# A change to a kernel

A Trainium2 kernel in raw Bass. Each change is traced through the code before it is run; then its result is given, and at the end why.

## The inputs

From the reference program:

~~~python
kernel_name = 'mk_metaformer_d1_conv_nhwc128_321da1'
~~~

The reference program's inputs, by name, type and shape:

~~~text
x: float32 [16, 128, 128, 128]
L0_conv_wq: float32 [128, 128]
L0_conv_bq: float32 [128]
L0_conv_wk: float32 [128, 128]
L0_conv_bk: float32 [128]
L0_conv_wv: float32 [128, 128]
L0_conv_bv: float32 [128]
L0_conv_wo: float32 [128, 128]
L0_conv_bo: float32 [128]
L0_conv_gamma: float32 [128]
L0_conv_beta: float32 [128]
L0_ffn_gate_w: float32 [64, 128]
L0_ffn_gate_b: float32 [64]
L0_ffn_weight1: float32 [64, 129, 512]
L0_ffn_weight2: float32 [64, 513, 128]
~~~

## The kernel

This version passes the check below. Parts that the changes do not touch are left out, as marked.

~~~python
from contextlib import ExitStack
import concourse.bass as bass
from concourse import mybir
F32 = mybir.dt.float32
U32 = mybir.dt.uint32
ALU = mybir.AluOpType
ACT = mybir.ActivationFunctionType
AX = mybir.AxisListType.X
P = 128
W = 128
TI = 4
NI = P // TI
IC = 4
NK = NI // IC
TC = TI * IC
CW = TC * W
IW = TI * W
XR = 4
NO = 3
HEADS = 8
E = 64
K = 8
EPS_C, EPS_O, EPS_T = 1e-6, 1e-5, 1e-5
SI = 8
NS = NI // SI
SW = SI * TI // 2 * P
HID = 512
HC = HID // P
L_LOAD, L_BNA, L_RA, L_NMU, L_U, L_TRU, L_UT, L_GRAM = 0, 5, 10, 12, 14, 16, 17, 18
S_G, S_A1, S_ATT, S_WP, S_MT = 51, 52, 53, 55, 56
L_MY, L_BNO, L_RO, L_Y, L_BETA, L_ACC = 57, 59, 60, 62, 63, 67
L_BNZ, L_STORE, L_RZ, L_ZN = 71, 71, 75, 76
L_TRZ, L_ZT, L_LOG, L_LTE = 77, 78, 79, 80
L_MAX, L_MAXI, L_EXP = 89, 91, 92
S_CROSS, S_TOP, S_TEXP, S_FIN = 121, 122, 123, 124
S_PART = 575
Q = 4
EQN = E // Q
NG = E // 4
SLOTS = NG + 7
SHARED = NI + 18
Z_ACT = 14 * NI + 4
def program(nc, x, wq, bq, wk, bk, wv, wo, gamma, beta, gate_w, gate_b, w1, w2, out):
    NB = x.shape[0]
    HW = x.shape[2] * x.shape[3]
    SCALE = float(HW) ** -0.5
    LAST = NB + 3
    assert LAST * NI > S_FIN + (NB - 1) * NI and S_PART > S_FIN + 1 + (NB - 2) * NI
    x_v = x.rearrange("b c h w -> c b (h w)")
    out_v = out.rearrange("b c h w -> c b (h w)")
    rows_v = out.rearrange("b c h w -> (b c h) w")
    with ExitStack() as ctx:
        def sb(name, shape, dt=F32):
            return ctx.enter_context(nc.sbuf_tensor(name, shape, dt))
        def bank(name):
            return ctx.enter_context(nc.psum_tensor(name, [P, 512], F32))
        def sem(name):
            return ctx.enter_context(nc.semaphore(name))
        U = sb("U", [P, 2, NK, CW])
        xa = sb("xa", [P, XR, CW])
        UT = sb("UT", [P, 3, IW])
        zT = sb("zT", [P, 3, IW])
        zn = sb("zn", [P, 2, IW])
        LTS = sb("LTS", [P, 2, SW])
        ident = sb("ident", [P, P])
        pick = sb("pick", [P, 2, P])
        gam = sb("gam", [P, W])
        bet = sb("bet", [P, W])
        mask = sb("mask", [P, P])
        wvn = sb("wvn", [P, P])
        wT = sb("wT", [P, 3, P])
# ... lines 72 to 84 left out
        MT = sb("MT", [P, 2, P])
# ... lines 86 to 89 left out
        CD = sb("CD", [P, 2, 2 * NS * K + NS])
        CI = sb("CI", [P, 2, NS * K], U32)
        NM = sb("NM", [P, 2, NS])
        soff = sb("soff", [P, NS * K])
        XV = sb("XV", [P, 2, NS * K]); XS = sb("XS", [P, 2, NS])
# ... lines 95 to 101 left out
        def over(view, *dims, at, dt=F32, parts=P):
# ... lines 103 to 106 left out
            at[0] += n
            assert at[0] <= view.shape[1], (at, view.shape)
            if dt is not F32:
                v = v.bitcast(dt)
            if len(dims) == 2:
                return v.rearrange("p (a b) -> p a b", a=dims[0])
            if len(dims) == 3:
                return v.rearrange("p (a b c) -> p a b c", a=dims[0], b=dims[1])
            return v
        wring = U[:, 0, :, :].rearrange("p k n -> p (k n)").rearrange("p (e n) -> p e n", e=EQN)
        R = xa[:, :, :].rearrange("p a n -> p (a n)").rearrange("p (q n w) -> p q n w", q=Q, w=W)
        half, at_h = U[:, 1, :, :].rearrange("p k n -> p (k n)"), [0]
        EQ = over(half, 2, NB, P, at=at_h)
        C = over(half, Q, 4 * W, at=at_h)
        V = over(half, 2, 4 * W, at=at_h)
# ... lines 122 to 124 left out
        OT = over(half, 2, NB, P, at=at_h)
# ... lines 126 to 128 left out
        FW = over(half, 2, NB, EQN, at=at_h)
        PT = over(half, 2, EQN, NB, at=at_h)
# ... lines 131 to 136 left out
        TQ = over(small, Q, NB, 2, at=at_s)
        rowf = over(small, Q, NB, at=at_s)
        idx = over(small, Q, NB, at=at_s, dt=U32); idxs = over(small, Q, NB, at=at_s, dt=U32)
        nfirst = over(small, Q, NB, at=at_s)
        vR = over(small, 2, NB, at=at_s); sR = over(small, 2, NB, at=at_s)
        rR = over(small, 2, NB, at=at_s); wvb = over(small, 2, NB, at=at_s)
        last_z, at_z = zn[:, :, :].rearrange("p a n -> p (a n)"), [0]
        before = over(last_z, P, at=at_z); CT = over(last_z, P, at=at_z, parts=E)
# ... lines 145 to 148 left out
        O = [bank(f"O{i}") for i in range(NO)]
        s_const = sem("s_const"); s_iota = sem("s_iota"); s_eps = sem("s_eps"); s_setup = sem("s_setup"); s_wtp = sem("s_wtp"); s_wtc = sem("s_wtc")
        s_x = [sem(f"s_x{i}") for i in range(XR)]
        s_acc = [sem(f"s_acc{i}") for i in range(2 * NK)]
        s_store = [sem(f"s_store{i}") for i in range(2 * NK)]
        s_setup_dve = sem("s_setup_dve")
        names = ("a_bn a_ln a_rstd a_nmu u_ready tru ut_ready gram g_copied a1 a1s att att_s "
# ... lines 156 to 158 left out
        S = {n: sem("s_" + n) for n in names}
        s_tail = sem("s_tail"); s_prep = sem("s_prep"); s_bias = sem("s_bias")
        s_rows = [[sem(f"s_rows{q}_{h}") for h in range(2)] for q in range(Q)]
        s_sc = [sem(f"s_sc{i}") for i in range(4)]
        s_w = [sem(f"s_w{i}") for i in range(4)]
        tnames = ("sel part cut code rowf idx codt codc row eq fst nf idxs rbn rvar rln rr wv cen fw pmm p_done "
                  "h ge trh ht o ou tro ott xt v cmm c").split()
        R_ = {n: sem("r_" + n) for n in tnames}
        def val(b):
            c, it = b
            return c if it is None else it * 2 + c
        def cnt(b, per, extra):
            c, it = b
            base = c * per + extra
            return base if it is None else it * (2 * per) + base
        def item(b, t, lag, per=1):
            c, it = b
            off, i = divmod(t - lag, NI)
            if it is None and not 0 <= c + off < NB:
                return None
            return ((c + off, it), i // per) if i % per == 0 else None
        def pair_of(b, t, lag):
            r = item(b, t, lag)
            return (r[0], r[1] // 2) if r and r[1] % 2 == 1 else None
        def once(b, t, step):
            return b[0] * NI + t == step
        def wait(eng, s, value):
            if not (isinstance(value, int) and value <= 0):
                eng.wait_ge(s, value)
        def dma_uses(b, extra=0):
            c, it = b
            base = 16 * (c // 2 + 1 + extra)
            return base if it is None else it * 16 + base
        def shared(a, i):
            return 2 if a[0] * NI + i < SHARED else 0
        def wait_u(eng, a, i):
            eng.wait_ge(S["u_ready"], cnt(a, NI, i + 1))
            wait(eng, S["u_pool"], min(cnt(a, NI, i + 1), SHARED))
        def on_act(a, i):
            return a[0] * NI + i >= Z_ACT and i % 4 != 3
        def wait_zn(eng, a, i):
            n = cnt(a, NI, i + 1)
            m = max(n - Z_ACT, 0)
            m -= m // 4
            wait(eng, S["zn"], n - m)
            wait(eng, S["zn_act"], m)
        def bodies(eng, body):
            for c in range(LAST):
                body((c, None))
        def chunk(b, k):
            return U[:, b[0] % 2, k, :]
        def utile(b, i, j):
            o = (i % IC) * IW + j * W
            return U[:, b[0] % 2, i // IC, o:o + W]
        def pair(ap, n):
            return ap[:, 2 * n * W:(2 * n + 2) * W].rearrange("p (h w) -> p w h", h=2)
        NCONST = 16 * 11
        block = ctx.enter_context(nc.Block())
        @block.sync
        def _(sp):
            for i, w in enumerate((wq, wk, wo)):
                sp.dma_start(nat[:, i, :], w).then_inc(s_const, 16)
            sp.dma_start(wvn[:, :], wv).then_inc(s_const, 16)
# ... lines 222 to 228 left out
            def body(b):
                for t in range(NI):
                    if r := item(b, t, L_LOAD, IC):
                        a, k = r
                        wait(sp, S["u_ready"], cnt(a, NI, IC * (k - XR + 1)))
                        wait(sp, S["u_pool"], min(cnt(a, NI, IC * (k - XR + 1)), SHARED))
                        bv = val(a)
                        sp.dma_start(xa[:, k % XR:k % XR + 1, :],
                                     x_v[:, bass.ds(bv, 1), k * CW:(k + 1) * CW]).then_inc(s_x[k % XR], 16)
                    if r := item(b, t, L_STORE, IC):
                        a, k = r
                        n = a[0] % 2 * NK + k
                        wait(sp, s_acc[n], dma_uses(a))
                        bv = val(a)
                        sp.dma_start(out_v[:, bass.ds(bv, 1), k * CW:(k + 1) * CW],
                                     U[:, a[0] % 2, k:k + 1, :]).then_inc(s_store[n], 16)
            bodies(sp, body)
            def weights(e):
                slot = e % EQN
                if e >= EQN:
                    sp.wait_ge(R_["o"], (e - EQN) // 4 + 1)
                sp.dma_start(wring[:, slot:slot + 1, 0:HID], w1v[0:W, e:e + 1, :]).then_inc(s_w[slot // 4], 16)
                sp.dma_start(wring[:, slot, HID:2 * HID].rearrange("p (a c o) -> p a c o", a=1, c=HC),
                             w2v[:, e:e + 1, :, :]).then_inc(s_w[slot // 4], 16)
            wait_zn(sp, (NB - 2, None), NI - 1)
            for k in range(NK):
                sp.wait_ge(s_store[k], 16 * (NB // 2))
            for e in range(EQN):
                weights(e)
            wait_zn(sp, (NB - 1, None), NI - 1)
            for k in range(NK):
                sp.wait_ge(s_store[NK + k], 16 * (NB // 2))
            sp.dma_start(b1s, w1[:, W, :]).then_inc(s_bias, 16)
            sp.dma_start(b2s, w2[:, HID, :]).then_inc(s_bias, 16)
# ... lines 263 to 267 left out
        def _(pool):
            gp = nc.gpsimd
            gp.memset(ident[:, :], 0.0).then_inc(s_iota, 1)
            gp.memset(mask[:, :], 0.0).then_inc(s_iota, 1)
            gp.memset(pick[:, :, :], 0.0).then_inc(s_iota, 1)
            for n, e in enumerate((EPS_C, EPS_O, EPS_T)):
                gp.memset(eps[:, n:n + 1], e).then_inc(s_eps, 1)
            pool.wait_ge(s_iota, 3)
            gp.affine_select(out=ident[:, :], in_=ident[:, :], compare_op=ALU.not_equal, fill=1.0, base=0,
                             pattern=[[-1, P]], channel_multiplier=1).then_inc(s_iota, 1)
            hd = P // HEADS
            mv = mask[:, :].rearrange("p (h d) -> p h d", d=hd)
            gp.affine_select(out=mv, in_=mv, compare_op=ALU.is_ge, fill=-1e30, base=0,
                             pattern=[[-hd, HEADS], [0, hd]], channel_multiplier=1).then_inc(s_iota, 1)
            for g in range(2):
                pv = pick[:, g, :].rearrange("p (r e) -> p r e", r=2)
                gp.affine_select(out=pv, in_=pv, compare_op=ALU.not_equal, fill=1.0, base=-g * E,
                                 pattern=[[0, 2], [-1, E]], channel_multiplier=1).then_inc(s_iota, 1)
            pool.wait_ge(s_iota, 7)
            gp.affine_select(out=mv, in_=mv, compare_op=ALU.is_ge, fill=-1e30, base=hd - 1,
                             pattern=[[hd, HEADS], [0, hd]], channel_multiplier=-1).then_inc(s_iota, 1)
            for g in range(2):
                pool.wait_ge(s_iota, 8 + g)
                gp.iota(soff[g * E:(g + 1) * E, :].rearrange("p (s k) -> p s k", k=K),
                        pattern=[[SW, NS], [0, K]], base=g * NS * SW, channel_multiplier=0,
                        allow_small_or_imprecise_dtypes=True).then_inc(s_iota, 1)
            pool.wait_ge(s_iota, 10)
            gp.iota(pos[:, :], pattern=[[1, 2 * NS * K]], base=0, channel_multiplier=0,
                    allow_small_or_imprecise_dtypes=True).then_inc(s_iota, 1)
            gp.iota(boff[:, :], pattern=[[HW, NB]], base=0, channel_multiplier=0,
                    allow_small_or_imprecise_dtypes=True).then_inc(s_prep, 1)
            pool.wait_ge(s_const, NCONST)
            bet_b = bet[:, :].unsqueeze(1).to_broadcast([P, TI, W])
            def rows(a, i):
                o = i % IC * IW
                return chunk(a, i // IC)[:, o:o + IW].rearrange("p (h w) -> p h w", w=W)
            def body(b):
                for t in range(NI):
                    if r := item(b, t, L_NMU, IC):
                        a, k = r
                        pool.wait_ge(S["a_rstd"], cnt(a, NK, k + 1))
                        wait(pool, S["u_ready"], cnt(a, NI, IC * (k - 1)))
                        wait(pool, S["u_pool"], min(cnt(a, NI, IC * (k - 1)), SHARED))
                        gp.tensor_tensor(nA[:, k % 2, :], stA[:, k % 2, :, 1], rA[:, k % 2, :], ALU.mult).then_inc(S["a_nmu"], 1)
                        pool.wait_ge(S["a_nmu"], cnt(a, 2 * NK, 2 * k + 1))
                        gp.tensor_scalar(nA[:, k % 2, :], nA[:, k % 2, :], -1.0, None, ALU.mult).then_inc(S["a_nmu"], 1)
                    if (r := item(b, t, L_U)) and shared(*r):
                        a, i = r
                        k = i // IC
                        pool.wait_ge(S["a_nmu"], cnt(a, 2 * NK, 2 * k + 2))
                        for j in range(TI - shared(a, i), TI):
                            h = i % IC * TI + j
                            last = gp.tensor_scalar(utile(a, i, j), xa[:, k % XR, h * W:(h + 1) * W], rA[:, k % 2, h:h + 1],
                                                    nA[:, k % 2, h:h + 1], ALU.mult, ALU.add)
                        last.then_inc(S["u_pool"], 1)
                    if r := item(b, t, L_BETA):
                        a, i = r
                        pool.wait_ge(S["y"], cnt(a, NI, i + 1))
                        gp.tensor_tensor(rows(a, i), rows(a, i), bet_b, ALU.add).then_inc(S["gb"], 1)
                    if r := item(b, t, L_Y):
                        a, i = r
                        pool.wait_ge(S["scaled"], cnt(a, NI, i + 1))
                        pool.wait_ge(S["o_r"], cnt(a, NI // 2, i // 2 + 1))
                        gp.tensor_tensor(rows(a, i), rows(a, i),
                                         rO[:, i // 2 % 2, i % 2 * TI:(i % 2 + 1) * TI].unsqueeze(2).to_broadcast([P, TI, W]),
                                         ALU.mult).then_inc(S["y"], 1)
                    if r := item(b, t, L_ACC, IC):
                        a, k = r
                        pool.wait_ge(S["gb"], cnt(a, NI, IC * k + IC))
                        bv = val(a)
                        gp.dma_start(U[:, a[0] % 2, k:k + 1, :],
                                     x_v[:, bass.ds(bv, 1), k * CW:(k + 1) * CW],
                                     accum_op=ALU.add).then_inc(s_acc[a[0] % 2 * NK + k], 16)
                    if (r := item(b, t, L_ZN)) and not on_act(*r):
                        a, i = r
                        k = i // IC
                        pool.wait_ge(S["z_r"], cnt(a, NK, k + 1))
                        wait(pool, S["trz"], cnt(a, NI, i - 1))
                        gp.tensor_tensor(zn[:, i % 2, :].rearrange("p (h w) -> p h w", w=W), rows(a, i),
                                         rZ[:, k % 2, i % IC * TI:(i % IC + 1) * TI].unsqueeze(2).to_broadcast([P, TI, W]),
                                         ALU.mult).then_inc(S["zn"], 1)
            bodies(pool, body)
            pool.wait_ge(S["trz"], NB * NI)
            gp.memset(before, 1.0).then_inc(s_prep, 1)
            pool.wait_ge(s_prep, 2)
            gp.affine_select(out=before, in_=before, compare_op=ALU.is_gt, fill=0.0,
                             base=0, pattern=[[-1, P]], channel_multiplier=1).then_inc(s_prep, 1)
            for q in range(Q):
                for n in range(NB):
                    if q == 0 and n in (0, NB - 1):
                        pool.wait_ge(R_["idx"], 1 if n == 0 else 2)
                        for k in range(2 * NK):
                            pool.wait_ge(s_store[k], 16 * (NB // 2 - (k >= NK and n == 0)))
                    gp.indirect_dma_start(out=R[:, q, n, :], out_offset=None, in_=rows_v,
                                          in_offset=bass.IndirectOffsetOnAxis(ap=idx[:, q, n:n + 1], axis=0),
                                          ).then_inc(s_rows[q][n // 8], 16)
            for q in range(Q):
                for h in range(2):
                    pool.wait_ge(s_rows[q][h], 128)
            for u in range(NG):
                q, g = divmod(u, 4)
                pool.wait_ge(R_["c"], u + 1)
                pool.wait_ge(R_["idxs"], u + 1)
                wait(pool, s_sc[g], 64 * q)
                for i in range(4):
                    n = 4 * g + i
                    gp.indirect_dma_start(out=rows_v,
                                          out_offset=bass.IndirectOffsetOnAxis(ap=idxs[:, q, n:n + 1], axis=0),
                                          in_=C[:, g, i * W:(i + 1) * W], in_offset=None,
                                          bounds_check=NB * P * P - 1, oob_is_err=False,
                                          compute_op=ALU.add).then_inc(s_sc[g], 16)
        @block.scalar
        def _(act):
            sc = nc.scalar
            sc.preload_act_table_set("natural_log_exp_and_others")
            act.wait_ge(s_eps, 3)
            def body(b):
                for t in range(NI):
                    if r := item(b, t, L_UT):
# ... lines 387 to 411 left out
                    if r := item(b, t, L_RA, IC):
                        a, k = r
                        act.wait_ge(S["a_bn"], cnt(a, NI, IC * k + IC))
                        wait(act, S["a_rstd"], cnt(a, NK, k))
                        sc.activation(sA[:, :], stA[:, k % 2, :, 2], ACT.Ln, scale=1.0 / W, bias=eps[:, 0:1]).then_inc(S["a_ln"], 1)
                        act.wait_ge(S["a_ln"], cnt(a, NK, k + 1))
                        wait(act, S["a_nmu"], cnt(a, 2 * NK, 2 * (k - 1)))
                        wait(act, S["u_pool"], min(cnt(a, NI, IC * (k - 1)), SHARED))
                        sc.activation(rA[:, k % 2, :], sA[:, :], ACT.Exp, scale=-0.5).then_inc(S["a_rstd"], 1)
                    if r := item(b, t, L_U):
                        a, i = r
                        k = i // IC
                        act.wait_ge(S["a_nmu"], cnt(a, 2 * NK, 2 * k + 2))
                        wait(act, S["zn"], cnt(a, NI, i + 1 - 2 * NI))
                        wait(act, s_store[a[0] % 2 * NK + k], dma_uses(a, -1))
                        for j in range(TI - shared(a, i)):
                            h = i % IC * TI + j
# ... lines 429 to 431 left out
                    if r := item(b, t, L_RZ, IC):
                        a, k = r
                        act.wait_ge(S["z_bn"], cnt(a, NI, IC * k + IC))
                        sc.activation(sZ[:, :], stZ[:, k % 2, :, 2], ACT.Ln, scale=1.0 / W, bias=eps[:, 2:3]).then_inc(S["z_ln"], 1)
                        act.wait_ge(S["z_ln"], cnt(a, NK, k + 1))
                        if not (a[0] == 0 and k < 2):
                            wait_zn(act, a if k else (a[0] - 1, None), IC * (k - 1) - 1 if k else NI - IC - 1)
                        sc.activation(rZ[:, k % 2, :], sZ[:, :], ACT.Exp, scale=-0.5).then_inc(S["z_r"], 1)
                    if (r := item(b, t, L_ZN)) and on_act(*r):
                        a, i = r
                        k = i // IC
                        act.wait_ge(S["z_r"], cnt(a, NK, k + 1))
                        wait(act, S["trz"], cnt(a, NI, i - 1))
                        o = i % IC * IW
# ... lines 446 to 468 left out
                    if (r := item(b, t, S_TEXP, NI)):
# ... lines 470 to 472 left out
                        sc.activation(eL[:, :, :], XV[:, :, 0:NS * K:K], ACT.Exp, bias=ng[:, 0:1]).then_inc(S["texp"], 1)
                    if (r := item(b, t, S_FIN + 1, NI)):
                        a, _ = r
                        act.wait_ge(S["rsum"], cnt(a, 1, 1))
                        sc.activation(T8[:, a[0], 0:K], e8[:, :], ACT.Identity, scale=sm[:, 1:2]).then_inc(S["tv"], 1)
            bodies(act, body)
            def scales(q):
                act.wait_ge(R_["rvar"], q + 1)
                sc.activation(sR[:, q % 2, :], vR[:, q % 2, :], ACT.Ln).then_inc(R_["rln"], 1)
                act.wait_ge(R_["rln"], q + 1)
                wait(act, R_["wv"], q - 1)
                sc.activation(rR[:, q % 2, :], sR[:, q % 2, :], ACT.Exp, scale=-0.5).then_inc(R_["rr"], 1)
            def pooled(q):
                act.wait_ge(R_["pmm"], q + 1)
                wait(act, R_["h"], 4 * (q - 1))
                sc.activation(PT[:, q % 2, :, :].rearrange("p e n -> p n e"),
                              T0[:, 0:NB * EQN].rearrange("p (n e) -> p n e", e=EQN), ACT.Copy).then_inc(R_["p_done"], 1)
            scales(0)
            for t in range(SLOTS):
                if t < NG and t % 4 == 0:
                    pooled(t // 4)
                if t < NG:
# ... lines 495 to 497 left out
                if 0 <= t - 2 < NG:
                    g = t - 2
                    act.wait_ge(R_["o"], g + 1)
                    wait(act, R_["tro"], g - 1)
                    sc.activation(OUTs[:, g % 2, :], O[2][:, 0:W], ACT.Copy).then_inc(R_["ou"], 1)
                if t < NG and t % 4 == 2 and t // 4 + 1 < Q:
                    scales(t // 4 + 1)
                if 0 <= t - 7 < NG:
                    u = t - 7
                    act.wait_ge(R_["cmm"], u + 1)
                    wait(act, s_sc[u % 4], 64 * (u // 4))
                    sc.activation(C[:, u % 4, :], MB[:, :], ACT.Copy).then_inc(R_["c"], 1)
        @block.tensor
        def _(pe):
            te = nc.tensor
            pe.wait_ge(s_iota, 7)
            pe.wait_ge(s_const, NCONST)
            for n in range(3):
                last = te.transpose(T0[:, n * P:(n + 1) * P], nat[:, n, :], ident[:, :])
            last.then_inc(s_wtp, 1)
            pe.wait_ge(s_setup, 1)
            te.transpose(MB[:, 0:E], gwn[:, 1, :], ident[0:E, 0:E]).then_inc(s_wtp, 1)
            pe.wait_ge(s_wtc, 2)
            def spread(n0, n1):
                pe.wait_ge(S["tv"], n1)
                if n0 == 0:
                    pe.wait_ge(S["ut_ready"], NB * NI)
                    pe.wait_ge(R_["sel"], 1)
                else:
                    pe.wait_ge(R_["cut"], 1)
                m = (n1 - n0) * 2 * K
                for j in range(Q):
                    last = te.matmul((G, T0)[j // 2][:, j % 2 * m:(j % 2 + 1) * m],
                                     sel[:, j, :],
                                     T8[0:E, n0:n1, :].rearrange("p n k -> p (n k)"), start=True, stop=True)
                last.then_inc(R_["part"], 1)
            def product(a, i):
                if i == 0:
                    pe.wait_ge(S["mt_ready"], cnt(a, 1, 1))
                wait(pe, S["scaled"], cnt(a, NI, i - NO + 1 if i >= NO else (-1, 0, -2)[i]))
                o = i % IC * IW
                te.matmul(O[i % NO][:, :], MT[:, a[0] % 2, :], chunk(a, i // IC)[:, o:o + IW],
                          start=True, stop=True).then_inc(S["my"], 1)
            def body(b):
                for t in range(NI):
                    if (r := item(b, t, S_CROSS, NI)):
                        a, _ = r
                        pe.wait_ge(S["cand"], cnt(a, NS, NS))
                        pe.wait_ge(S["seg_exp"], cnt(a, NS, NS))
                        c, it = a
                        pe.wait_ge(S["mt_ready"], cnt(a, 1, 3 if it is not None else min(3, NB - c)))
                        n = 2 * NS * K + NS
                        for g in range(2):
# ... lines 551 to 580 left out
                        wait_u(pe, a, i)
                        wait(pe, S["ut_ready"], cnt(a, NI, i))
                        for j in range(TI):
                            last = te.transpose(T0[:, j * W:(j + 1) * W], utile(a, i, j), ident[:, :])
                        last.then_inc(S["tru"], 1)
                    if r := item(b, t, L_TRZ):
                        a, i = r
                        wait_zn(pe, a, i)
                        wait(pe, S["zt_ready"], cnt(a, NI, i))
                        for j in range(TI):
                            last = te.transpose(T1[:, j * W:(j + 1) * W], zn[:, i % 2, j * W:(j + 1) * W], ident[:, :])
                        last.then_inc(S["trz"], 1)
                    if r := item(b, t, L_MY):
                        product(*r)
                    if r := item(b, t, L_GRAM):
                        a, i = r
                        pe.wait_ge(S["ut_ready"], cnt(a, NI, i + 1))
                        if i == 0:
                            wait(pe, S["g_copied"], cnt(a, 1, 0))
                        for j in range(TI):
                            v = UT[:, (a[0] * NI + i) % 3, j * W:(j + 1) * W]
                            last = te.matmul(G[:, 0:P], v, v, start=(i == 0 and j == 0), stop=(i == NI - 1 and j == TI - 1))
                        last.then_inc(S["gram"], 1)
                    if once(b, t, S_PART):
                        spread(0, NB - 1)
            bodies(pe, body)
            spread(NB - 1, NB)
            pe.wait_ge(R_["cut"], 2)
            te.transpose(G[0:E, 0:P], TQ[:, :, :, 1].rearrange("p q n -> p (q n)"), ident[:, :]).then_inc(R_["codt"], 1)
            def pooling(q):
                pe.wait_ge(R_["fw"], q + 1)
                wait(pe, R_["p_done"], q)
                for n in range(NB):
                    last = te.matmul(T0[:, n * EQN:(n + 1) * EQN], R[:, q, n, :], FW[:, q % 2, n, :], start=True, stop=True)
                last.then_inc(R_["pmm"], 1)
            def biases(out, g, b):
                for i in range(4):
                    te.matmul(out[32 * i:32 * i + 32, :], ident[0:E, 4 * g + i:4 * g + i + 1].to_broadcast([E, 32]), b,
                              start=True, stop=False)
            def layer1(g):
                q = g // 4
                if g % 4 == 0:
                    pe.wait_ge(R_["p_done"], q + 1)
                wait(pe, R_["ge"], g - 1)
                biases(O[g % 2], g, b1s)
                pe.wait_ge(s_w[g % 4], 128 * (q + 1))
                for i in range(4):
                    e = 4 * g + i
                    last = te.matmul(O[g % 2][32 * i:32 * i + NB, :], PT[:, q % 2, e % EQN, :], wring[:, e % EQN, 0:HID],
                                     start=False, stop=True)
                last.then_inc(R_["h"], 1)
            def turn1(g):
                pe.wait_ge(R_["ge"], g + 1)
                wait(pe, R_["ht"], g)
                for c in range(HC):
                    last = te.transpose(T1[:, c * P:(c + 1) * P], Hs[:, g % 2, c * P:(c + 1) * P], ident[:, :])
                last.then_inc(R_["trh"], 1)
            def layer2(g):
                pe.wait_ge(R_["ht"], g + 1)
                wait(pe, R_["ott"], g)
                biases(O[2][:, 0:W], g, b2s)
                for c in range(HC):
                    for i in range(4):
                        e = (4 * g + i) % EQN
                        last = te.matmul(O[2][32 * i:32 * i + NB, 0:W], HTs[:, g % 2, c * P + 32 * i:c * P + 32 * i + NB],
                                         wring[:, e, HID + c * W:HID + (c + 1) * W], start=False, stop=(c == HC - 1))
                last.then_inc(R_["o"], 1)
            def turn2(g):
                pe.wait_ge(R_["ou"], g + 1)
                te.transpose(O[2][:, W:W + P], OUTs[:, g % 2, :], ident[:, :]).then_inc(R_["tro"], 1)
            def codes(u):
                if u == 0:
                    pe.wait_ge(R_["codc"], 1)
                wait(pe, R_["eq"], u)
                q, g = divmod(u, 4)
                for i in range(4):
                    r = q * NB + 4 * g + i
                    last = te.matmul(G[:, i * P:(i + 1) * P], ident[0:E, r:r + 1].to_broadcast([E, P]), CT, start=True, stop=True)
                last.then_inc(R_["row"], 1)
            def outputs(u):
                q, g = divmod(u, 4)
                pe.wait_ge(R_["ott"], 4 * q + 4)
                wait(pe, R_["v"], u)
                for i in range(4):
                    last = te.transpose(LT[:, i * W:(i + 1) * W],
                                        OT[:, q % 2, 4 * g + i, :], ident[:, :])
                last.then_inc(R_["xt"], 1)
            def combine(u):
                q, g = divmod(u, 4)
                pe.wait_ge(R_["v"], u + 1)
                wait(pe, R_["c"], u)
                for i in range(4):
                    last = te.matmul(MB[:, i * W:(i + 1) * W], EQ[:, q % 2, 4 * g + i, :], V[:, u % 2, i * W:(i + 1) * W],
                                     start=True, stop=True)
                last.then_inc(R_["cmm"], 1)
            pe.wait_ge(s_bias, 32)
            for t in range(SLOTS):
                if t < NG and t % 4 == 0:
                    pooling(t // 4)
                if t < NG:
# ... lines 681 to 690 left out
                    layer2(t - 2)
                if 0 <= t - 7 < NG:
                    combine(t - 7)
        @block.vector
        def _(dve):
            ve = nc.vector
            dve.wait_ge(s_const, NCONST)
            chain = [0]
            def link(ins):
                chain[0] += 1
                ins.then_inc(s_setup_dve, 1)
                dve.wait_ge(s_setup_dve, chain[0])
            link(ve.tensor_scalar(hbk[:, :], hbk[:, :], float(HW), None, ALU.mult))
            link(ve.tensor_reduce(gws[:, 0:1], gwn[:, 0, :], AX, ALU.add))
            link(ve.tensor_scalar(gws[:, 1:2], gws[:, 0:1], 1.0 / W, None, ALU.mult))
            ve.tensor_scalar(gwn[:, 1, :], gwn[:, 0, :], gws[:, 1:2], None, ALU.subtract).then_inc(s_setup, 1)
            dve.wait_ge(s_wtp, 1)
            ve.tensor_copy(wT[:, :, :], T0[:, 0:3 * P].rearrange("p (n f) -> p n f", n=3)).then_inc(s_wtc, 1)
            dve.wait_ge(s_wtp, 2)
            ve.tensor_copy(gwT[:, :], MB[:, 0:E]).then_inc(s_wtc, 1)
            dve.wait_ge(s_iota, 11)
            ve.tensor_reduce(mask8[:, :], ident[:, :].rearrange("p (k e) -> p k e", e=EQN), AX, ALU.add)
            ve.tensor_reduce(fold[:, :], ident[:, :].rearrange("p (k e) -> p e k", e=EQN), AX, ALU.add)
            def places(n0, n1):
                u = 1 if n0 == 0 else 2
                m, c = n1 - n0, 6 * (u - 1)
                dve.wait_ge(R_["part"], u)
                dve.wait_ge(S["crossed"], n1)
                tmp = [v[:, 0:4 * m * K].rearrange("p (x k) -> p x k", k=K) for v in (picked, more)]
                for h in range(2):
                    ve.tensor_tensor(tmp[h], (G, T0)[h][:, 0:2 * m * 2 * K].rearrange("p (x k) -> p x k", k=K),
                                     mask8[:, :].unsqueeze(1).to_broadcast([P, 2 * m * 2, K]), ALU.mult).then_inc(R_["code"], 1)
                dve.wait_ge(R_["code"], c + 2)
                for h in range(2):
                    last = ve.tensor_reduce(TQ[:, 2 * h:2 * h + 2, n0:n1, :],
                                            tmp[h].rearrange("p (q n v) k -> p q n v k", q=2, v=2),
                                            AX, ALU.add)
                last.then_inc(R_["cut"], 1)
                dve.wait_ge(R_["cut"], u)
                f, w = slice(n0, n1), slice(0, Q * m)
                ve.tensor_copy(cu[:, 0, w].rearrange("p (q n) -> p q n", q=Q), TQ[:, :, f, 1]).then_inc(R_["code"], 1)
                dve.wait_ge(R_["code"], c + 3)
                ve.tensor_scalar(cu[:, 1, w], cu[:, 0, w], P - 1, 7, ALU.bitwise_and, ALU.logical_shift_left)
                ve.tensor_scalar(cu[:, 2, w], cu[:, 0, w], 6, 15 * 8, ALU.logical_shift_right, ALU.bitwise_and)
                ve.tensor_scalar(cu[:, 3, w], cu[:, 0, w], 11, 4, ALU.logical_shift_right, ALU.bitwise_and)
                ve.tensor_scalar(cu[:, 4, w], cu[:, 0, w], 7, 3, ALU.logical_shift_right, ALU.bitwise_and).then_inc(R_["code"], 1)
                dve.wait_ge(R_["code"], c + 4)
                ve.tensor_tensor(cu[:, 1, w], cu[:, 1, w], cu[:, 2, w], ALU.add)
                ve.tensor_tensor(cu[:, 3, w], cu[:, 3, w], cu[:, 4, w], ALU.add).then_inc(R_["code"], 1)
                dve.wait_ge(R_["code"], c + 5)
                ve.tensor_tensor(tokf[:, w], cu[:, 1, w], cu[:, 3, w], ALU.add).then_inc(R_["code"], 1)
                dve.wait_ge(R_["code"], c + 6)
                dve.wait_ge(s_prep, 1)
                ve.tensor_tensor(rowf[:, :, f], tokf[:, w].rearrange("p (q n) -> p q n", q=Q), boff[:, f].unsqueeze(1).to_broadcast([P, Q, m]),
                                 ALU.add).then_inc(R_["rowf"], 1)
                dve.wait_ge(R_["rowf"], u)
                ve.tensor_copy(idx[:, :, f], rowf[:, :, f]).then_inc(R_["idx"], 1)
            def body(b):
                for t in range(NI):
# ... lines 750 to 761 left out
                    if r := item(b, t, L_BNA):
                        a, i = r
                        k = i // IC
                        if i % IC == 0:
                            c, it = a
                            base = 16 * (2 * c + k // XR + 1)
                            dve.wait_ge(s_x[k % XR], base if it is None else it * 64 + base)
                            wait(dve, S["a_nmu"], cnt(a, 2 * NK, 2 * (k - 1)))
                        for n in range(TI // 2):
                            j = i % IC * TI + 2 * n
# ... lines 772 to 777 left out
                    if (r := item(b, t, S_TOP, NI)):
# ... lines 779 to 786 left out
                        dve.sem_inc(S["tick"], 1)
                        ve.max(tv[:, :], xv).then_inc(S["t0"], 1)
                        dve.wait_ge(S["t0"], cnt(a, 3, 1))
                        ve.tensor_scalar(ng[:, :], tv[:, 0:1], -1.0, None, ALU.mult).then_inc(S["t1"], 1)
                        dve.sem_inc(S["tick"], 1)
                        ve.max_index(tp[:, :], tv[:, :], xv).then_inc(S["t0"], 1)
# ... lines 793 to 809 left out
                    if (r := item(b, t, S_ATT, NI)):
# ... lines 811 to 813 left out
                        dve.wait_ge(S["att_s"], cnt(a, 1, 1))
                        ve.tensor_reduce(mx[:, 0:1], At[:, :], AX, ALU.max, negate=True).then_inc(S["nmx"], 1)
                    if (r := item(b, t, S_ATT + 1, NI)):
                        a, _ = r
# ... lines 818 to 823 left out
                    if (r := item(b, t, S_MT, NI)):
                        a, _ = r
                        dve.wait_ge(S["mt"], cnt(a, 1, 1))
                        ve.tensor_copy(MT[:, a[0] % 2, :], MB[:, 0:P]).then_inc(S["mt_ready"], 1)
                    if (r := item(b, t, S_FIN, NI)):
                        a, _ = r
                        dve.wait_ge(S["texp"], cnt(a, 1, 1))
# ... lines 831 to 836 left out
                    if r := item(b, t, L_BNZ):
                        a, i = r
                        k = i // IC
                        if i % IC == 0:
                            dve.wait_ge(s_acc[a[0] % 2 * NK + k], dma_uses(a))
                            wait(dve, S["z_ln"], cnt(a, NK, k - 1))
                        for n in range(TI // 2):
                            j = i % IC * TI + 2 * n
                            last = ve.bn_stats(stZ[:, k % 2, j:j + 2, :].rearrange("p n s -> p (n s)"), pair(chunk(a, k), j // 2))
                        last.then_inc(S["z_bn"], 1)
                    if r := item(b, t, L_MAX, SI):
                        a, s = r
                        q = a[0] % 2
                        dve.wait_ge(S["lt_done"], cnt(a, NI // 2, (SI * s + SI) // 2))
                        if s == 0:
                            wait(dve, S["cross"], cnt(a, 1, -1))
                        dve.sem_inc(S["tick"], 1)
                        ve.max(CD[:, q, s * K:(s + 1) * K], LTS[:, s % 2, :]).then_inc(S["seg_v"], 1)
                    if (r := item(b, t, L_MAXI, SI)):
                        a, s = r
                        q = a[0] % 2
                        dve.wait_ge(S["seg_v"], cnt(a, NS, s + 1))
                        dve.sem_inc(S["tick"], 1)
                        ve.max_index(CI[:, q, s * K:(s + 1) * K], CD[:, q, s * K:(s + 1) * K], LTS[:, s % 2, :]).then_inc(S["seg_i"], 1)
                        ve.tensor_scalar(NM[:, q, s:s + 1], CD[:, q, s * K:s * K + 1], -1.0, None, ALU.mult).then_inc(S["seg_nm"], 1)
                    if once(b, t, S_PART - 1):
                        dve.wait_ge(S["gram"], NB * NI)
                        ve.tensor_copy(sel.rearrange("p q (k e) -> p q k e", e=EQN),
                                       ident[0:E, 0:E].rearrange("p (q e) -> p q e", e=EQN).unsqueeze(2).to_broadcast([E, Q, K, EQN])
                                       ).then_inc(R_["sel"], 1)
                    if once(b, t, S_PART + 2):
                        places(0, NB - 1)
            bodies(dve, body)
            places(NB - 1, NB)
            dve.wait_ge(R_["codt"], 1)
            dve.wait_ge(S["trz"], NB * NI)
            ve.tensor_copy(CT, G[0:E, 0:P]).then_inc(R_["codc"], 1)
            def prepare(q):
                p = q % 2
                for h in range(2):
                    dve.wait_ge(s_rows[q][h], 128)
                    for m in range(4):
                        n = 8 * h + 2 * m
                        last = ve.bn_stats(stR[:, p, n:n + 2, :].rearrange("p n s -> p (n s)"),
                                           R[:, q, n:n + 2, :].rearrange("p h w -> p w h"))
                last.then_inc(R_["rbn"], 1)
                dve.wait_ge(R_["rbn"], q + 1)
                wait(dve, R_["rln"], q - 1)
                ve.tensor_scalar(vR[:, p, :], stR[:, p, :, 2], 1.0 / W, EPS_T, ALU.mult, ALU.add).then_inc(R_["rvar"], 1)
                ve.tensor_tensor(R[:, q, :, :], R[:, q, :, :], stR[:, p, :, 1].unsqueeze(2).to_broadcast([P, NB, W]),
                                 ALU.subtract).then_inc(R_["cen"], 1)
                dve.wait_ge(R_["rr"], q + 1)
                ve.tensor_tensor(wvb[:, p, :], TQ[:, q, :, 0], rR[:, p, :], ALU.mult).then_inc(R_["wv"], 1)
                dve.wait_ge(R_["wv"], q + 1)
                dve.wait_ge(R_["cen"], q + 1)
                wait(dve, R_["pmm"], q - 1)
                ve.tensor_tensor(FW[:, p, :, :], fold[:, :].unsqueeze(1).to_broadcast([P, NB, EQN]),
                                 wvb[:, p, :].unsqueeze(2).to_broadcast([P, NB, EQN]), ALU.mult).then_inc(R_["fw"], 1)
            def equal(u):
                q, g = divmod(u, 4)
                f = slice(4 * g, 4 * g + 4)
                dve.wait_ge(R_["row"], u + 1)
# ... lines 899 to 911 left out
                ve.tensor_tensor(idxs[:, q, f], nfirst[:, q, f], rowf[:, q, f], ALU.add).then_inc(R_["idxs"], 1)
            for n in range(NK):
                dve.wait_ge(s_store[NK + n], 16 * (NB // 2))
            prepare(0)
            for t in range(SLOTS):
# ... lines 917 to 925 left out
                if 0 <= t - 7 < NG:
                    u = t - 7
                    q, g = divmod(u, 4)
                    dve.wait_ge(R_["xt"], u + 1)
                    wait(dve, R_["cmm"], u - 1)
# ... lines 931 to 937 left out
                if t < NG:
                    equal(t)
                if t < NG and t % 4 == 2 and t // 4 + 1 < Q:
                    prepare(t // 4 + 1)
_INS = ["x", "L0_conv_wq", "L0_conv_bq", "L0_conv_wk", "L0_conv_bk", "L0_conv_wv", "L0_conv_wo", "L0_conv_gamma",
        "L0_conv_beta", "L0_ffn_gate_w", "L0_ffn_gate_b", "L0_ffn_weight1", "L0_ffn_weight2"]
def kernel(**inputs):
# ... lines 945 to 949 left out
    for name in _INS:
        a = np.ascontiguousarray(inputs[name])
        arrays[f"in_{name}"] = a
        args.append(nc.dram_tensor(f"in_{name}", a.shape, F32, kind="ExternalInput").ap())
    shape = inputs["x"].shape
    args.append(nc.dram_tensor("out_dram", shape, F32, kind="ExternalOutput").ap())
# ... lines 956 to 959 left out
~~~

## The check

Each version is built for the chip and then run in the instruction-level simulator with its race detector on. The run must end, and the outputs must be finite and agree with the reference within bounds. A version can fail by a data race, a semaphore race, a deadlock, NaN or inf, wrong values, a read of memory that it has not written, or a refusal by the build. The simulator fills memory that was never written with NaN and refuses most reads of bytes that still belong to an earlier tile.

## Change 1, to the kernel above

~~~diff
--- before.py
+++ after.py
@@ -33,7 +33,8 @@
 L_TRZ, L_ZT, L_LOG, L_LTE = 77, 78, 79, 80
 L_MAX, L_MAXI, L_EXP = 89, 91, 92
 S_CROSS, S_TOP, S_TEXP, S_FIN = 121, 122, 123, 124
-S_PART = 575
+PARTS = ((545, 0, 14), (576, 14, 15))
+S_GATH = 570
 Q = 4
 EQN = E // Q
 NG = E // 4
@@ -45,7 +46,7 @@
     HW = x.shape[2] * x.shape[3]
     SCALE = float(HW) ** -0.5
     LAST = NB + 3
-    assert LAST * NI > S_FIN + (NB - 1) * NI and S_PART > S_FIN + 1 + (NB - 2) * NI
+    assert LAST * NI > S_FIN + (NB - 1) * NI and all(t > S_FIN + 1 + (n - 1) * NI for t, _, n in PARTS)
     x_v = x.rearrange("b c h w -> c b (h w)")
     out_v = out.rearrange("b c h w -> c b (h w)")
     rows_v = out.rearrange("b c h w -> (b c h) w")
@@ -301,6 +302,10 @@
             def rows(a, i):
                 o = i % IC * IW
                 return chunk(a, i // IC)[:, o:o + IW].rearrange("p (h w) -> p h w", w=W)
+            def gather(q, n):
+                gp.indirect_dma_start(out=R[:, q, n, :], out_offset=None, in_=rows_v,
+                                      in_offset=bass.IndirectOffsetOnAxis(ap=idx[:, q, n:n + 1], axis=0),
+                                      ).then_inc(s_rows[q][n // 8], 16)
             def body(b):
                 for t in range(NI):
                     if r := item(b, t, L_NMU, IC):
@@ -346,21 +351,25 @@
                         gp.tensor_tensor(zn[:, i % 2, :].rearrange("p (h w) -> p h w", w=W), rows(a, i),
                                          rZ[:, k % 2, i % IC * TI:(i % IC + 1) * TI].unsqueeze(2).to_broadcast([P, TI, W]),
                                          ALU.mult).then_inc(S["zn"], 1)
+                    g = b[0] * NI + t - S_GATH
+                    if 0 <= g < Q * (NB - 2):
+                        if g == 0:
+                            pool.wait_ge(R_["idx"], 1)
+                            for k in range(2 * NK):
+                                pool.wait_ge(s_store[k], 16 * (NB // 2 - 1))
+                        gather(*divmod(g, NB - 2))
             bodies(pool, body)
             pool.wait_ge(S["trz"], NB * NI)
             gp.memset(before, 1.0).then_inc(s_prep, 1)
             pool.wait_ge(s_prep, 2)
             gp.affine_select(out=before, in_=before, compare_op=ALU.is_gt, fill=0.0,
                              base=0, pattern=[[-1, P]], channel_multiplier=1).then_inc(s_prep, 1)
-            for q in range(Q):
-                for n in range(NB):
-                    if q == 0 and n in (0, NB - 1):
-                        pool.wait_ge(R_["idx"], 1 if n == 0 else 2)
-                        for k in range(2 * NK):
-                            pool.wait_ge(s_store[k], 16 * (NB // 2 - (k >= NK and n == 0)))
-                    gp.indirect_dma_start(out=R[:, q, n, :], out_offset=None, in_=rows_v,
-                                          in_offset=bass.IndirectOffsetOnAxis(ap=idx[:, q, n:n + 1], axis=0),
-                                          ).then_inc(s_rows[q][n // 8], 16)
+            for n in (NB - 2, NB - 1):
+                pool.wait_ge(R_["idx"], n - NB + 4)
+                for k in range(NK):
+                    pool.wait_ge(s_store[n % 2 * NK + k], 16 * (NB // 2))
+                for q in range(Q):
+                    gather(q, n)
             for q in range(Q):
                 for h in range(2):
                     pool.wait_ge(s_rows[q][h], 128)
@@ -518,13 +527,12 @@
             pe.wait_ge(s_setup, 1)
             te.transpose(MB[:, 0:E], gwn[:, 1, :], ident[0:E, 0:E]).then_inc(s_wtp, 1)
             pe.wait_ge(s_wtc, 2)
-            def spread(n0, n1):
+            def spread(u, n0, n1):
                 pe.wait_ge(S["tv"], n1)
                 if n0 == 0:
                     pe.wait_ge(S["ut_ready"], NB * NI)
                     pe.wait_ge(R_["sel"], 1)
-                else:
-                    pe.wait_ge(R_["cut"], 1)
+                wait(pe, R_["cut"], u)
                 m = (n1 - n0) * 2 * K
                 for j in range(Q):
                     last = te.matmul((G, T0)[j // 2][:, j % 2 * m:(j % 2 + 1) * m],
@@ -601,11 +609,12 @@
                             v = UT[:, (a[0] * NI + i) % 3, j * W:(j + 1) * W]
                             last = te.matmul(G[:, 0:P], v, v, start=(i == 0 and j == 0), stop=(i == NI - 1 and j == TI - 1))
                         last.then_inc(S["gram"], 1)
-                    if once(b, t, S_PART):
-                        spread(0, NB - 1)
+                    for u, (step, n0, n1) in enumerate(PARTS):
+                        if once(b, t, step):
+                            spread(u, n0, n1)
             bodies(pe, body)
-            spread(NB - 1, NB)
-            pe.wait_ge(R_["cut"], 2)
+            spread(len(PARTS), NB - 1, NB)
+            pe.wait_ge(R_["cut"], 3)
             te.transpose(G[0:E, 0:P], TQ[:, :, :, 1].rearrange("p q n -> p (q n)"), ident[:, :]).then_inc(R_["codt"], 1)
             def pooling(q):
                 pe.wait_ge(R_["fw"], q + 1)
@@ -711,8 +720,7 @@
             dve.wait_ge(s_iota, 11)
             ve.tensor_reduce(mask8[:, :], ident[:, :].rearrange("p (k e) -> p k e", e=EQN), AX, ALU.add)
             ve.tensor_reduce(fold[:, :], ident[:, :].rearrange("p (k e) -> p e k", e=EQN), AX, ALU.add)
-            def places(n0, n1):
-                u = 1 if n0 == 0 else 2
+            def places(u, n0, n1):
                 m, c = n1 - n0, 6 * (u - 1)
                 dve.wait_ge(R_["part"], u)
                 dve.wait_ge(S["crossed"], n1)
@@ -859,15 +867,16 @@
                         dve.sem_inc(S["tick"], 1)
                         ve.max_index(CI[:, q, s * K:(s + 1) * K], CD[:, q, s * K:(s + 1) * K], LTS[:, s % 2, :]).then_inc(S["seg_i"], 1)
                         ve.tensor_scalar(NM[:, q, s:s + 1], CD[:, q, s * K:s * K + 1], -1.0, None, ALU.mult).then_inc(S["seg_nm"], 1)
-                    if once(b, t, S_PART - 1):
+                    if once(b, t, PARTS[0][0] - 1):
                         dve.wait_ge(S["gram"], NB * NI)
                         ve.tensor_copy(sel.rearrange("p q (k e) -> p q k e", e=EQN),
                                        ident[0:E, 0:E].rearrange("p (q e) -> p q e", e=EQN).unsqueeze(2).to_broadcast([E, Q, K, EQN])
                                        ).then_inc(R_["sel"], 1)
-                    if once(b, t, S_PART + 2):
-                        places(0, NB - 1)
+                    for u, (step, n0, n1) in enumerate(PARTS):
+                        if once(b, t, step + 2):
+                            places(u + 1, n0, n1)
             bodies(dve, body)
-            places(NB - 1, NB)
+            places(len(PARTS) + 1, NB - 1, NB)
             dve.wait_ge(R_["codt"], 1)
             dve.wait_ge(S["trz"], NB * NI)
             ve.tensor_copy(CT, G[0:E, 0:P]).then_inc(R_["codc"], 1)
~~~

### Trace

1. The hunks, in order.
   - Constants: `S_PART = 575` becomes `PARTS = ((545, 0, 14), (576, 14, 15))` and `S_GATH = 570`.
   - The assert now covers each part.
   - Pool: a helper `gather(q, n)` writes `R[:, q, n, :]` from `rows_v` through `idx`, and increments `s_rows[q][n // 8]` by 16.
   - Pool body: one gather per step from `S_GATH`, gated at `g == 0` by `R_["idx"]` and all `s_store`.
   - Pool tail: the double loop over q and n is replaced by gathers for n = NB-2 and NB-1 only.
   - PE: `spread(u, n0, n1)` waits on `R_["cut"]` for u. There are now three spreads into G and T0, and the codt wait is for cut 3.
   - DVE: `places(u, n0, n1)` is called three times, and the `sel` copy moves to step 544.

2. Sizes. TI = 4 gives NI = 32 and IC = 4 gives NK = 8. `prepare` covers n = 8h + 2m and the next one, for h in 0..1 and m in 0..3, which is 16 batches, so NB = 16. The old assert agrees: 575 > 125 + 14*32 = 573. LAST = NB + 3 = 19, and `for c in range(LAST)` with `for t in range(NI)` gives steps 0 to 18*32 + 31 = 607.

3. New assert: 545 > 125 + 13*32 = 541, and 576 > 125 + 14*32 = 573. 608 > 124 + 480 = 604. All hold, so the build does not stop there.

4. Is `sel` written too early? Step 544 waits `S["gram"]` for 512. PE issues the last gram at step 18 + 511 = 529, so the wait can be met, and it covers every read of UT. Where `sel` lies is left out. The spread then waits `R_["sel"]` 1 before it reads.

5. Are G and T0 free for the spread at 545? T0's last transpose belongs to step 527 and `ut_ready` 512 says it was drained. G's last gram is at 529 and its copy belongs to S_G = 51 + 480 = 531. `product` for batch 15 at step 57 + 480 = 537 waits `mt_ready` 16, which ends the attention chain that starts from the G copy, and the same PE queue passes it before 545. The intermediate lines of the chain are left out. `tv` >= 14 comes from ACT at step 125 + 13*32 = 541. The PE wait can therefore be met.

6. Counts across the three places calls. `code` rises by 2+1+1+1+1 = 6 per call, and c = 6*(u-1) gives 0, 6, 12. `part` reaches 1, 2, 3; `cut` 1, 2, 3; `idx` 1, 2, 3. Spread u = 1 waits cut 1, and cut 1 comes after the products that read G and T0, through the wait on `code` c + 2. Spread u = 2 waits cut 2 the same way. The transpose into G waits cut 3, so TQ is complete. For picked and more, m = 14 is smaller than the former 15.

7. Does the gather at step 570 overwrite live bytes? R lies over all of xa (4*16*128 = 8192 floats, as XR*CW = 4*2048). `idx` 1 follows `part` 1, which follows `ut_ready` 512, and each of those transposes went through `wait_u`. So every ACT and Pool read of xa is complete, and the DVE statistics precede those. This overlap is closed by the `ut_ready` wait in `spread`.

8. Are the rows in DRAM ready? Batches 0 to 13 are seven stores on each of 16 semaphores, and the wait is for 16*(8-1) = 112. Could an eighth store's partial increments meet it early? The Trainium skill's DMA page warns that two DMAs in flight on one semaphore can fill each other's count. Here ACT waits `s_store` for `dma_uses(a, -1)` before it rewrites the chunk, which is 112 for batches 14 and 15, so store eight is issued only after the seventh has landed. The 112 can come only from the first seven. The tail waits 128 for each parity before batches 14 and 15.

9. Are all gathers issued? The code is `g = b[0] * NI + t - S_GATH`, with `if 0 <= g < Q * (NB - 2)` and then `gather(*divmod(g, NB - 2))`. The range wanted is 0..55.
   - First trip: step 570 is b = 17, t = 26, g = 0, so (q, n) = (0, 0).
   - Middle: step 576 is b = 18, t = 0, g = 6, so (0, 6). Step 584 gives g = 14, so (1, 0).
   - Last: step 607 is b = 18, t = 31, g = 37, so divmod(37, 14) = (2, 9).
   
   Steps 608 to 625 would be needed for g = 38..55, and the loop has none. There is one gather per trip, because the lines sit in the `for t` body with no inner loop.

10. Does the tail issue the missing ones? It loops `for n in (NB - 2, NB - 1)` over all q, so only n = 14 and 15. Missing are q = 2 with n = 10..13 and q = 3 with n = 0..13, which is 4 + 14 = 18 gathers. That agrees with 56 - 38.

11. Counts on `s_rows`, against the wait of 128.
    - q = 0 and q = 1: n 0..7 give 8*16 = 128; n 8..13 plus 14 and 15 give 128.
    - `s_rows[2][0]`: n 0..7, 128.
    - `s_rows[2][1]`: n = 8, 9, 14, 15, which is 64.
    - `s_rows[3][0]`: 0.
    - `s_rows[3][1]`: n = 14, 15, which is 32.
    
    Pool executes `pool.wait_ge(s_rows[q][h], 128)` for every q and h, and stops at q = 2, h = 1 with 64. DVE's `prepare(2)` waits for the same value and stops as well. No other printed line increments these semaphores; the removed double loop was what issued every (q, n).

12. Can another failure come earlier? The tail Pool gathers need idx 3 from the third places call, which needs spread 2 on PE, which needs `tv` 16 and cut 2. None of these depends on a missing gather, so the run reaches the stuck waits. DVE's `prepare(0)` and `prepare(1)` have full rows. No unordered access was found on the way.

13. Weighing. The early spreads, the xa overlap and the store counts look closed. The gather schedule needs 56 steps after 570 while only 38 remain, so 18 gathers are never issued on any schedule, and Pool and DVE wait for ever on `s_rows[2][1]`. The forecast is a hang.

Verdict before the run: it deadlocks (chance of passing: 3 in 100).

### Result

The version deadlocked.

~~~text
DeadlockException: Deadlock detected!
simulate(): machine quiescent with 45 timeline(s) still parked — deadlock:
  core 0 I-17015: parked on SemWait { wait: SyncWait { sync_type: semaphore, id: 229, ant_name: Some("r_rvar"), wait_mode: sem_ge_imm, wait_value: Some(3), wait_reg: None }, receive_overhead_ns: 8 }
  core 0 I-29089: parked on SemWait { wait: SyncWait { sync_type: semaphore, id: 244, ant_name: Some("r_ott"), wait_mode: sem_ge_imm, wait_value: Some(5), wait_reg: None }, receive_overhead_ns: 29 }
  core 0 I-36223: parked on SemWait { wait: SyncWait { sync_type: semaphore, id: 204, ant_name: Some("s_rows2_1"), wait_mode: sem_ge_imm, wait_value: Some(128), wait_reg: None }, receive_overhead_ns: 7 }
[cut]
~~~

## Trying a fix

Steps 9 to 11 found this fault: `s_rows2_1` parked below 128 is their 64, and `r_rvar` 3 is ACT in `scales(2)`, behind `prepare(2)`. A repair must issue g = 38 to 55 once each; after `bodies(pool, body)`, the first gather's waits already cover them.

~~~diff
--- before.py
+++ after.py
@@ -360,4 +360,6 @@
                         gather(*divmod(g, NB - 2))
             bodies(pool, body)
+            for g in range(LAST * NI - S_GATH, Q * (NB - 2)):
+                gather(*divmod(g, NB - 2))
             pool.wait_ge(S["trz"], NB * NI)
             gp.memset(before, 1.0).then_inc(s_prep, 1)
~~~

The range runs from 608 - 570 = 38 to 55, so with the body and the tail every (q, n) is gathered once and all eight `s_rows` semaphores reach 128. The added gathers write their own slices of R and need only `idx` 1 and stores already waited for. The remaining risk is a fault that the hang hid, such as an overlay in left-out lines written earlier by `places`; the printed waits make that unlikely. Chance of passing: 87 in 100.

The patched version passed the check.

The run confirms that 38 gathers in the loop, 18 after it and 8 in the tail let every `s_rows` wait pass; the patched version was not run on a chip. The patch cures the fault and adds no wait. It gives up the spreading of those 18 over loop steps, which now follow all of Pool's loop work. A start `S_GATH` of at most 552 would fit all 56 trips in the loop; no run shown tests that.

## Why change 1 failed

The rule is arithmetic in the code: a wait can pass only if the increments issued on its semaphore reach its value. Before the change, the double loop over `q` and `n` in Pool's tail issued every gather whatever the length of the schedule, so each half of a row had its eight increments of 16. A chip would hang too, since no other printed line increments that semaphore.

The trace in hindsight. The forecast was right. Steps 9 to 11 decided it, and the recount gives the same numbers; the patched version, which adds only the missing gathers, passed. Steps 5 and 6 rest partly on left-out lines (the attention chain, the shapes of `picked` and `more`), and neither run shows a fault there. The store counts in step 8 follow from printed waits. The closing of the xa overlap in step 7 also rests on the left-out lines that read xa in ACT and increment `u_ready` and `ut_ready`. The pass agrees with both.

To carry over. When a complete loop is spread, one item per step, over a fixed-length schedule, check that start step plus item count does not pass the schedule's last step plus one, or that later code issues the rest, and sum the increments of each semaphore against its waits.
